# A change to a kernel

A Trainium2 kernel in Tile for eight cores. Each change is traced through the code before it is run; then its result is given, and at the end why.

## The inputs

From the reference program:

~~~python
kernel_name = 'mk_adj_resnorm_d2_adj_r2_fa58e3'
~~~

The reference program's inputs, by name, type and shape, before any split over the cores:

~~~text
x: bfloat16 [128, 128, 128]
adj: bfloat16 [128, 128]
L0_gnn_Wg0: bfloat16 [128, 128]
L0_gnn_bg0: bfloat16 [128]
L0_gnn_Wg1: bfloat16 [128, 128]
L0_gnn_bg1: bfloat16 [128]
L0_gnn_Wih: bfloat16 [4, 512, 128]
L0_gnn_Whh: bfloat16 [4, 512, 128]
L0_gnn_bih: bfloat16 [4, 512]
L0_gnn_bhh: bfloat16 [4, 512]
L1_gnn_W1: bfloat16 [256, 128]
L1_gnn_b1: bfloat16 [256]
L1_gnn_g1: bfloat16 [256]
L1_gnn_be1: bfloat16 [256]
L1_gnn_W2: bfloat16 [128, 256]
L1_gnn_b2: bfloat16 [128]
L1_gnn_g2: bfloat16 [128]
L1_gnn_be2: bfloat16 [128]
~~~

## The kernel

This version passes the check below.

~~~python
import contextlib
import math
import concourse.bass as bass
from concourse import mybir
from concourse.libnrt import (
    PhysicalAddress,
    get_dma_mask_from_physical,
    logical_to_physical_core_id,
)
from concourse.masks import make_identity
BF = mybir.dt.bfloat16
F32 = mybir.dt.float32
I32 = mybir.dt.int32
ALU = mybir.AluOpType
ACTF = mybir.ActivationFunctionType
ENG = mybir.EngineType
AX = mybir.AxisListType
NB = 16
T = 128
D = 128
NROW = NB * T
NTOT = 8 * NROW
EPS = 1e-5
CHUNK = (2, 3, 0, 1)
GW = 256
SKEW = 1
NOP = "nop"
PRE = "pre"
LAG = 2
def input_shard_spec():
    return {"x": (("core_a", "core_b", "hbm"), None, None)}
def _phys(logical, arm):
    return logical_to_physical_core_id(logical, arm.node_id_4, trn_type="TRN2")
def kernel(tc, ins, outs):
    nc = tc.nc
    out = outs[0]
    V, S, P, G = nc.vector, nc.scalar, nc.tensor, nc.gpsimd
    with tc.sbuf_pool(name="const", bufs=1) as cp, tc.sbuf_pool(
        name="work", bufs=4
    ) as wp:
        pools = {}
        stack = contextlib.ExitStack()
        def ptile(nm):
            return pools["a"].tile([128, 2, 512], F32, name=nm, tag="L")
        def btile(nm):
            return pools["b"].tile([128, 512], F32, name=nm, tag="B")
        def mtile(nm):
            return pools["b"].tile([128, 512], F32, name=nm, tag="M", bufs=2)
        adj = cp.tile([128, 128], BF, name="adj")
        xs = [cp.tile([128, 4, D], BF, name=f"xs{k}") for k in range(4)]
        wg = cp.tile([128, 2, 128], BF, name="wg")
        bg = cp.tile([128, 2, 128], BF, name="bg")
        wih = [cp.tile([128, 4, 128], BF, name=f"wih{p}") for p in range(4)]
        whh = [None] + [cp.tile([128, 4, 128], BF, name=f"whh{p}") for p in range(1, 4)]
        bias = cp.tile([128, 4, 4, 128], BF, name="bias")
        w1 = cp.tile([128, 2, 128], BF, name="w1")
        w2 = cp.tile([128, 2, 128], BF, name="w2")
        gb = cp.tile([1, 6, 128], BF, name="gb")
        ones = cp.tile([128, 512], BF, name="ones")
        idf = cp.tile([128, 128], F32, name="idf")
        idb = cp.tile([128, 128], BF, name="idb")
        epsc = cp.tile([128, 1], F32, name="epsc")
        mhalf = cp.tile([128, 4], F32, name="mhalf")
        warm = cp.tile([128, 1], F32, name="warm")
        x_t = ins["x"].rearrange("b t d -> t b d")
        def wload(dst, nm, p):
            nc.sync.dma_start(out=dst[p][:], in_=ins[nm][p, :, :].rearrange("(q j) h -> q j h", j=4))
        nc.sync.dma_start(out=adj[:], in_=ins["adj"][:, :])
        nc.scalar.dma_start(out=xs[0][:], in_=x_t[:, 0:4, :])
        nc.sync.dma_start(out=wg[:, 0, :], in_=ins["L0_gnn_Wg0"][:, :])
        nc.scalar.dma_start(out=xs[1][:], in_=x_t[:, 4:8, :])
        make_identity(nc, idf[:])
        V.memset(epsc[:], EPS)
        V.memset(mhalf[:], -0.5)
        V.memset(bg[:], 0.0)
        V.memset(ones[:], 1.0)
        S.activation(warm[:], epsc[:], ACTF.Sigmoid)
        nc.sync.dma_start(out=bg[0:1, 0, :], in_=ins["L0_gnn_bg0"][:].unsqueeze(0))
        nc.sync.dma_start(out=wg[:, 1, :], in_=ins["L0_gnn_Wg1"][:, :])
        nc.sync.dma_start(out=bg[0:1, 1, :], in_=ins["L0_gnn_bg1"][:].unsqueeze(0))
        wload(wih, "L0_gnn_Wih", 0)
        nc.sync.dma_start(out=xs[2][:], in_=x_t[:, 8:12, :])
        G.memset(bias[:], 0.0)
        for r, nm in ((0, "L0_gnn_bih"), (1, "L0_gnn_bhh")):
            nc.sync.dma_start(
                out=bias[r : r + 1, :, :, :].rearrange("o p g h -> o (p g h)"),
                in_=ins[nm][:, :].flatten().unsqueeze(0),
            )
        nc.sync.dma_start(out=xs[3][:], in_=x_t[:, 12:16, :])
        for p in (1, 2, 3):
            wload(wih, "L0_gnn_Wih", p)
            wload(whh, "L0_gnn_Whh", p)
        nc.sync.dma_start(out=w1[:], in_=ins["L1_gnn_W1"].rearrange("(k p) d -> p k d", p=128))
        nc.sync.dma_start(out=w2[:], in_=ins["L1_gnn_W2"].rearrange("o (k h) -> o k h", k=2))
        nc.sync.dma_start(out=gb[:, 0:2, :], in_=ins["L1_gnn_g1"].rearrange("(o k h) -> o k h", o=1, k=2))
        nc.sync.dma_start(out=gb[:, 2:4, :], in_=ins["L1_gnn_be1"].rearrange("(o k h) -> o k h", o=1, k=2))
        nc.sync.dma_start(out=gb[:, 4, :], in_=ins["L1_gnn_g2"][:].unsqueeze(0))
        nc.sync.dma_start(out=gb[:, 5, :], in_=ins["L1_gnn_be2"][:].unsqueeze(0))
        cen = cp.tile([128, 128], BF, name="cen")
        cen4 = cp.tile([128, 4, 128], BF, name="cen4")
        sel1 = cp.tile([32, 4], F32, name="sel1")
        sel2 = cp.tile([16, 2], F32, name="sel2")
        V.tensor_copy(idb[:], idf[:])
        V.tensor_scalar(cen[:], idf[:], -1.0 / 128, None, ALU.add)
        recv1 = cp.tile([32, 128], F32, name="recv1")
        recv2 = cp.tile([16, 128], F32, name="recv2")
        recv = cp.tile([128, 4, 7, 512], BF, name="recv")
        with tc.collective(
            replica_groups=[list(range(8))],
            shared_outs=[recv1[:], recv2[:], recv[:]],
            sems=6,
        ) as cc:
            pools["a"] = stack.enter_context(tc.psum_pool(name="psa", bufs=4))
            p0 = ptile("p0")
            adjT_ps = p0[:, 0, :].bitcast(BF)[:, 0:128]
            P.transpose(adjT_ps, adj[:], idb[:])
            adjT = cp.tile([128, 128], BF, name="adjT")
            V.tensor_copy(adjT[:], adjT_ps)
            P.matmul(p0[:, 1, 0:128], lhsT=ones[:, 0:128], rhs=adjT[:], start=True, stop=True)
            rsum = cp.tile([128, 128], BF, name="rsum")
            V.tensor_copy(rsum[:], p0[:, 1, 0:128])
            wihT = [cp.tile([128, 4, 128], BF, name=f"wihT{p}") for p in range(4)]
            whhT = [None] + [cp.tile([128, 4, 128], BF, name=f"whhT{p}") for p in range(1, 4)]
            gbias = cp.tile([128, 4], F32, name="gbias")
            w1T = cp.tile([128, 2, 128], BF, name="w1T")
            w2T = cp.tile([128, 2, 128], BF, name="w2T")
            def wtrans(ps, bank, dst, src):
                V.tensor_scalar(src[64:96], src[64:96], 2.0, None, ALU.mult)
                pv = ps[:, bank, :].bitcast(BF)
                for j in range(4):
                    P.transpose(pv[:, j * 128 : (j + 1) * 128], src[:, j, :], idb[:])
                pw = pv[:, 0:512].rearrange("h (j g m) -> h g m j", j=4, g=4)
                dw = dst[:].rearrange("h s (m j) -> h s m j", j=4)
                return (dw, pw)
            def wcopy(dw, pw):
                V.tensor_copy(dw[:, 0:2], pw[:, 2:4])
                V.tensor_copy(dw[:, 2:4], pw[:, 0:2])
            hT = [cp.tile([128, 4, T], BF, name=f"hT{k}") for k in range(4)]
            xc = [cp.tile([128, 4, D], BF, name=f"xc{k}") for k in range(4)]
            x1 = [cp.tile([128, 4, D], BF, name=f"x1_{k}") for k in range(4)]
            z = [cp.tile([128, 2, 512], BF, name=f"z{k}") for k in range(4)]
            bst1 = cp.tile([128, 2, 4, 6], F32, name="bst1")
            ahT = cp.tile([128, 128], BF, name="ahT")
            aff = cp.tile([128, 6], F32, name="aff")
            rsq = 1.0 / math.sqrt(128.0)
            def lstm_step(st, k, p, j, bs):
                nb = len(bs)
                nw = T // p
                N = nb * nw
                win = hT[k][:, bs[0] : bs[0] + nb, 0 : nw * p].rearrange("h b (i p) -> h b i p", p=p)
                src = win[:, :, :, j]
                ns = 3 if j == 0 else 4
                if j == 0:
                    yield PRE
                ps = ptile("pl").rearrange("p a b -> p (a b)")
                def gate(s):
                    return ps[:, s * GW : s * GW + N]
                for s in range(ns):
                    P.matmul(gate(s), lhsT=wihT[p - 1][:, s, :], rhs=src, start=(s % 2 == 0), stop=False)
                    if j == 0 or s > 0:
                        P.matmul(
                            gate(s), lhsT=bias[:, p - 1, CHUNK[s], :], rhs=ones[:, 0:N],
                            start=False, stop=(j == 0 and s in (1, 2)),
                        )
                if j > 0:
                    yield PRE
                    for s in range(4):
                        P.matmul(
                            gate(s), lhsT=whhT[p - 1][:, s, :], rhs=st["h"][:, 0:N], start=False, stop=(s % 2 == 1)
                        )
                gt = wp.tile([128, 4, GW], BF, name="gt", bufs=6)
                pv = ps.rearrange("p (s n) -> p s n", s=4)
                if j == 0:
                    S.activation(gt[:, 0:3, 0:N], pv[:, 0:3, 0:N], ACTF.Sigmoid)
                else:
                    S.activation(gt[:, 0, 0:N], pv[:, 0, 0:N], ACTF.Tanh, bias=gbias[:, p - 1 : p], scale=0.5)
                    S.activation(gt[:, 1:4, 0:N], pv[:, 1:4, 0:N], ACTF.Sigmoid)
                def finish():
                    c = wp.tile([128, GW], BF, name="c", bufs=8)
                    t2 = wp.tile([128, GW], BF, name="t2")
                    if j == 0:
                        V.tensor_scalar(t2[:, 0:N], gt[:, 0, 0:N], 2.0, -1.0, ALU.mult, ALU.add)
                        V.tensor_tensor(c[:, 0:N], t2[:, 0:N], gt[:, 2, 0:N], ALU.mult)
                    else:
                        t1 = wp.tile([128, GW], BF, name="t1")
                        V.tensor_tensor(t2[:, 0:N], gt[:, 0, 0:N], gt[:, 2, 0:N], ALU.mult)
                        V.tensor_tensor(t1[:, 0:N], gt[:, 3, 0:N], st["c"][:, 0:N], ALU.mult)
                        V.tensor_tensor(c[:, 0:N], t1[:, 0:N], t2[:, 0:N], ALU.add)
                    th = wp.tile([128, GW], BF, name="th")
                    S.activation(th[:, 0:N], c[:, 0:N], ACTF.Tanh)
                    if j == p - 1:
                        V.tensor_tensor(
                            src, gt[:, 1, 0:N].rearrange("p (b i) -> p b i", b=nb),
                            th[:, 0:N].rearrange("p (b i) -> p b i", b=nb), ALU.mult,
                        )
                    else:
                        h = wp.tile([128, GW], BF, name="h", bufs=8)
                        V.tensor_tensor(h[:, 0:N], gt[:, 1, 0:N], th[:, 0:N], ALU.mult)
                        st["h"] = h
                    st["c"] = c
                yield finish
            def stream(k):
                fb = [128, 4, 128]
                hv = hT[k][:].rearrange("p b t -> p (b t)")
                ps = ptile("pf")
                for i in range(4):
                    P.matmul(ps[:, 0, i * 128 : (i + 1) * 128], lhsT=xs[k][:, i, :], rhs=adjT[:], start=True, stop=True)
                uT = wp.tile([128, 512], BF, name="uT")
                yield lambda: V.tensor_copy(uT[:], ps[:, 0, :])
                ps2 = ptile("pf2")
                P.matmul(ps2[:, 0, :], lhsT=bg[:, 0, :], rhs=rsum[:].unsqueeze(1).to_broadcast(fb), start=True, stop=False)
                P.matmul(ps2[:, 0, :], lhsT=wg[:, 0, :], rhs=uT[:], start=False, stop=True)
                h0 = wp.tile([128, 512], BF, name="h0")
                yield lambda: S.activation(h0[:], ps2[:, 0, :], ACTF.Relu)
                ps3 = ptile("pf3")
                P.matmul(ps3[:, 0, :], lhsT=ones[:, 0:128], rhs=bg[:, 1, :].unsqueeze(1).to_broadcast(fb), start=True, stop=False)
                for i in range(4):
                    sl = slice(i * 128, (i + 1) * 128)
                    P.matmul(ps3[:, 0, sl], lhsT=h0[:, sl], rhs=wg[:, 1, :], start=False, stop=(i == 3))
                vv = wp.tile([128, 512], BF, name="vv")
                yield lambda: V.tensor_copy(vv[:], ps3[:, 0, :])
                ps4 = ptile("pf4")
                for i in range(4):
                    sl = slice(i * 128, (i + 1) * 128)
                    P.matmul(ps4[:, 0, sl], lhsT=vv[:, sl], rhs=adjT[:], start=True, stop=True)
                def fin():
                    S.activation(hv, ps4[:, 0, :], ACTF.Relu)
                    xm = wp.tile([128, 4], F32, name="xm")
                    V.tensor_reduce(xm[:], xs[k][:], AX.X, ALU.add)
                    G.tensor_scalar(xm[:], xm[:], 1.0 / 128, None, ALU.mult)
                    G.tensor_tensor(xc[k][:], xs[k][:], xm[:].unsqueeze(2).to_broadcast([128, 4, D]), ALU.subtract)
                yield fin
                for h in range(2):
                    yield from lstm_step({}, k, 1, 0, (2 * h, 2 * h + 1))
                for p in (2, 3, 4):
                    st = {}
                    for j in range(p):
                        yield from lstm_step(st, k, p, j, (0, 1, 2, 3))
                py = ptile("py")
                P.matmul(py[:, 0, :], lhsT=idb[:], rhs=xc[k][:], start=True, stop=False)
                for i in range(4):
                    P.matmul(py[:, 0, i * 128 : (i + 1) * 128], lhsT=hT[k][:, i, :], rhs=cen[:], start=False, stop=(i == 3))
                ms = wp.tile([128, 4], F32, name="ms")
                rms = wp.tile([128, 4], F32, name="rms")
                def sumsq():
                    for i in range(4):
                        jk = wp.tile([128, 128], BF, name="jk")
                        S.activation(jk[:], py[:, 0, i * 128 : (i + 1) * 128], ACTF.Square, scale=rsq, accum_out=ms[:, i : i + 1])
                    G.tensor_scalar(ms[:], ms[:], EPS, None, ALU.add)
                    G.tensor_tensor(rms[:], ms[:], mhalf[:], ALU.pow)
                yield sumsq
                if k < 3:
                    yield NOP
                V.tensor_tensor(
                    x1[k][:], py[:, 0, :].rearrange("p (b d) -> p b d", b=4),
                    rms[:].unsqueeze(2).to_broadcast(fb), ALU.mult,
                )
                pa = ptile("pa")
                for i in range(4):
                    P.matmul(pa[:, 0, i * 128 : (i + 1) * 128], lhsT=x1[k][:, i, :], rhs=ahT[:], start=True, stop=True)
                ag = wp.tile([128, 512], BF, name="ag")
                yield lambda: S.activation(ag[:], pa[:, 0, :], ACTF.Copy)
                pz = ptile("pz")
                for q in range(2):
                    P.matmul(pz[:, q, :], lhsT=w1T[:, q, :], rhs=ag[:], start=True, stop=True)
                def zout():
                    for q in range(2):
                        V.bn_stats(bst1[:, q, k, :], pz[:, q, :])
                    S.activation(z[k][:], pz[:], ACTF.Copy)
                yield zout
            def weights():
                V.tensor_scalar(bias[0:2, :, 2, :], bias[0:2, :, 2, :], 2.0, None, ALU.mult)
                ps = ptile("pw0")
                for p in range(4):
                    P.matmul(ps[:, 1, p : p + 1], lhsT=bias[:, p, 2, :], rhs=ones[:, 0:1], start=True, stop=True)
                a0 = wtrans(ps, 0, wihT[0], wih[0])
                def fin0():
                    V.tensor_scalar(gbias[:], ps[:, 1, 0:4], 0.5, None, ALU.mult)
                    wcopy(*a0)
                yield fin0
                for p in (1, 2, 3):
                    ps = ptile("pw")
                    a = wtrans(ps, 0, wihT[p], wih[p])
                    b = wtrans(ps, 1, whhT[p], whh[p])
                    def fin(a=a, b=b):
                        wcopy(*a)
                        wcopy(*b)
                    yield fin
                ps = ptile("pw")
                pb = ps[:, 0, :].bitcast(BF)
                for n, wt in enumerate((w1[:, 0, :], w1[:, 1, :], w2[:, 0, :], w2[:, 1, :])):
                    P.transpose(pb[:, n * 128 : (n + 1) * 128], wt, idb[:])
                def fin():
                    V.tensor_copy(w1T[:].rearrange("p a b -> p (a b)"), pb[:, 0:256])
                    V.tensor_copy(w2T[:].rearrange("p a b -> p (a b)"), pb[:, 256:512])
                yield fin
                for j in range(4):
                    G.tensor_copy(cen4[:, j, :], cen[:])
                for sel, n in ((sel1, 4), (sel2, 2)):
                    V.tensor_reduce(sel[:], idf[0 : 8 * n, 0 : 8 * n].rearrange("p (r n) -> p n r", n=n), AX.X, ALU.add)
                    V.tensor_scalar(sel[:], sel[:], 0.125, None, ALU.mult)
                rs = cp.tile([128, 4], F32, name="rs")
                junk = cp.tile([128, 128], F32, name="junk")
                adi = cp.tile([128, 128], F32, name="adi")
                dg = cp.tile([128, 128], F32, name="dg")
                V.tensor_reduce(rs[:, 0:1], adj[:], AX.X, ALU.add)
                V.tensor_reduce(rs[:, 1:2], adjT[:], AX.X, ALU.add)
                V.tensor_tensor(junk[:], adj[:], idf[:], ALU.mult)
                V.tensor_reduce(rs[:, 2:3], junk[:], AX.X, ALU.add)
                V.tensor_tensor(rs[:, 0:1], rs[:, 0:1], rs[:, 1:2], ALU.add)
                V.tensor_tensor(rs[:, 0:1], rs[:, 0:1], rs[:, 2:3], ALU.subtract)
                G.tensor_tensor(adi[:], adj[:], idf[:], ALU.add)
                dinv = rs[:, 3:4]
                G.tensor_scalar(rs[:, 0:1], rs[:, 0:1], 1.0, None, ALU.add)
                G.tensor_tensor(dinv, rs[:, 0:1], mhalf[:, 0:1], ALU.pow)
                yield lambda: V.tensor_scalar(dg[:], idf[:], dinv, None, ALU.mult)
                p2 = ptile("p2")
                P.matmul(p2[:, 0, 0:128], lhsT=adi[:], rhs=dg[:], start=True, stop=True)
                for n in range(6):
                    P.matmul(p2[:, 1, n : n + 1], lhsT=gb[:, n, :], rhs=ones[0:1, 0:1], start=True, stop=True)
                def fin2():
                    V.tensor_scalar(ahT[:], p2[:, 0, 0:128], dinv, None, ALU.mult)
                    V.tensor_copy(aff[:], p2[:, 1, 0:6])
                yield fin2
            gens = [stream(k) for k in range(4)] + [weights()]
            start = [SKEW * k for k in range(4)] + [2]
            live = [True] * 5
            pend = []
            rnd = 0
            with contextlib.nullcontext():
                cur = [None] * 5
                def flush(k):
                    while any(q == k for q, _ in pend):
                        pend.pop(0)[1]()
                def ahead(k):
                    if live[k] and cur[k] is None:
                        flush(k)
                        cur[k] = next(gens[k], False)
                        live[k] = cur[k] is not False
                while any(live):
                    turn = [k for k in range(5) if live[k] and rnd >= start[k]]
                    for n, k in enumerate(turn):
                        ahead(k)
                        ahead(turn[(n + 1) % len(turn)])
                        if not live[k]:
                            continue
                        fb = next(gens[k]) if cur[k] == PRE else cur[k]
                        cur[k] = None
                        if fb != NOP:
                            pend.append((k, fb))
                        while len(pend) > LAG:
                            pend.pop(0)[1]()
                    rnd += 1
                while pend:
                    pend.pop(0)[1]()
            stack.close()
            pools["b"] = stack.enter_context(tc.psum_pool(name="psb", bufs=6))
            mv1 = cp.tile([128, 2, 2], F32, name="mv1")
            for q in range(2):
                V.bn_aggr(mv1[:, q, :], bst1[:, q, :, :])
            for q in range(2):
                V.scalar_tensor_tensor(
                    mv1[:, q, 1:2], mv1[:, q, 0:1], mv1[:, q, 0:1], mv1[:, q, 1:2], ALU.mult, ALU.add
                )
            pg = mtile("pg")
            P.matmul(pg[0:4, 0:128], lhsT=mv1[:].rearrange("p a b -> p (a b)"), rhs=idf[:], start=True, stop=True)
            st1 = cp.tile([4, 128], F32, name="st1")
            V.tensor_copy(st1[:], pg[0:4, 0:128])
            n1 = cc.remote_dma_broadcast_einops(recv1[:], st1[:], remote_sem=cc.sems[4], repeat="R p f -> S (R p) f")
            x1T = [cp.tile([128, 512], BF, name=f"x1T{k}") for k in range(4)]
            for k in range(4):
                pt = btile("pt")
                pv = pt[:].bitcast(BF)
                for i in range(4):
                    P.transpose(pv[:, i * 128 : (i + 1) * 128], x1[k][:, i, :], idb[:])
                if k % 2:
                    V.tensor_copy(x1T[k][:], pv[:, 0:512])
                else:
                    S.activation(x1T[k][:], pv[:, 0:512], ACTF.Copy)
            def coeffs(mean, ex2, n, nm):
                nm2 = cp.tile([128, n], F32, name=nm + "a")
                std = cp.tile([128, n], F32, name=nm + "c")
                V.scalar_tensor_tensor(nm2[:], mean, -1.0, mean, ALU.mult, ALU.mult)
                V.tensor_tensor(nm2[:], nm2[:], ex2, ALU.add)
                V.tensor_scalar(nm2[:], nm2[:], 0.0, None, ALU.max)
                S.activation(std[:], nm2[:], ACTF.Sqrt, bias=epsc[:])
                V.reciprocal(std[:], std[:])
                return std
            cc.wait_inc(cc.sems[4], n1, acquire=[recv1[:]])
            pr = mtile("pr")
            P.matmul(pr[:, 0:4], lhsT=recv1[:], rhs=sel1[:], start=True, stop=True)
            m1 = cp.tile([128, 2, 2], F32, name="m1")
            V.tensor_copy(m1[:].rearrange("p a b -> p (a b)"), pr[:, 0:4])
            rstd1 = coeffs(m1[:, :, 0], m1[:, :, 1], 2, "bn1")
            sc1 = cp.tile([128, 2], F32, name="sc1")
            sh1 = cp.tile([128, 2], F32, name="sh1")
            ns1 = cp.tile([128, 2], F32, name="ns1")
            V.tensor_tensor(sc1[:], rstd1[:], aff[:, 0:2], ALU.mult)
            V.tensor_tensor(ns1[:], m1[:, :, 0], sc1[:], ALU.mult)
            V.tensor_tensor(sh1[:], aff[:, 2:4], ns1[:], ALU.subtract)
            V.tensor_tensor(ns1[:], ns1[:], aff[:, 2:4], ALU.subtract)
            po = [btile(f"po{k}") for k in range(4)]
            bst = cp.tile([128, 4, 6], F32, name="bst")
            for k in range(4):
                r0 = wp.tile([128, 512], BF, name="r0")
                r1 = wp.tile([128, 512], BF, name="r1")
                S.activation(r0[:], z[k][:, 0, :], ACTF.Relu, bias=sh1[:, 0:1], scale=sc1[:, 0:1])
                V.tensor_scalar(r1[:], z[k][:, 1, :], sc1[:, 1:2], ns1[:, 1:2], ALU.mult, ALU.max)
                pk = po[k][:]
                P.matmul(pk, lhsT=w2T[:, 1, :], rhs=r1[:], start=True, stop=False)
                P.matmul(pk, lhsT=w2T[:, 0, :], rhs=r0[:], start=False, stop=True)
                V.bn_stats(bst[:, k, :], pk)
            mv = cp.tile([128, 2], F32, name="mv")
            V.bn_aggr(mv[:], bst[:])
            st2c = cp.tile([128, 2], F32, name="st2c")
            G.tensor_copy(st2c[:, 0:1], mv[:, 0:1])
            V.scalar_tensor_tensor(st2c[:, 1:2], mv[:, 0:1], mv[:, 0:1], mv[:, 1:2], ALU.mult, ALU.add)
            px = mtile("px")
            P.matmul(px[0:2, 0:128], lhsT=st2c[:], rhs=idf[:], start=True, stop=True)
            st2 = cp.tile([2, 128], F32, name="st2")
            V.tensor_copy(st2[:], px[0:2, 0:128])
            n2 = cc.remote_dma_broadcast_einops(recv2[:], st2[:], remote_sem=cc.sems[5], repeat="R p f -> S (R p) f")
            nml = cp.tile([128, 1], F32, name="nml")
            V.tensor_scalar(nml[:], mv[:, 0:1], -1.0, None, ALU.mult)
            oc = [cp.tile([128, 512], BF, name=f"oc{k}") for k in range(4)]
            for k in range(4):
                pk = po[k][:]
                if k // 2:
                    V.tensor_scalar(oc[k][:], pk, nml[:], None, ALU.add)
                else:
                    S.activation(oc[k][:], pk, ACTF.Identity, bias=nml[:])
            x1v = [t[:].rearrange("p (q j) -> p j q", j=4) for t in x1T]
            ocv = [t[:].rearrange("p (q j) -> p j q", j=4) for t in oc]
            pys = []
            for k in range(4):
                pb = btile("pyo")[:]
                pys.append(pb)
                for j in range(4):
                    P.matmul(pb[:, j * 128 : (j + 1) * 128], lhsT=x1v[k][:, j, :], rhs=idb[:], start=(j == 0), stop=False)
            cc.wait_inc(cc.sems[5], n2, acquire=[recv2[:]])
            P.matmul(px[:, 256:258], lhsT=recv2[:], rhs=sel2[:], start=True, stop=True)
            m2 = cp.tile([128, 2], F32, name="m2")
            V.tensor_copy(m2[:], px[:, 256:258])
            rstd2 = coeffs(m2[:, 0:1], m2[:, 1:2], 1, "bn2")
            sc2 = cp.tile([128, 1], F32, name="sc2")
            dm = cp.tile([128, 1], F32, name="dm")
            dmat = cp.tile([128, 128], BF, name="dmat")
            sh2 = cp.tile([128, 128], BF, name="sh2")
            V.tensor_tensor(dm[:], mv[:, 0:1], m2[:, 0:1], ALU.subtract)
            V.tensor_tensor(sc2[:], rstd2[:], aff[:, 4:5], ALU.mult)
            V.tensor_scalar(dmat[:], cen[:], sc2[:], None, ALU.mult)
            V.scalar_tensor_tensor(dm[:], dm[:], sc2[:], aff[:, 5:6], ALU.mult, ALU.add)
            V.tensor_scalar(sh2[:], ones[:, 0:128], dm[:], None, ALU.mult)
            res = [cp.tile([128, 4, 128], BF, name=f"res{k}") for k in range(4)]
            for k in range(4):
                pb = pys[k]
                for j in range(4):
                    P.matmul(pb[:, j * 128 : (j + 1) * 128], lhsT=ocv[k][:, j, :], rhs=dmat[:], start=False, stop=False)
                P.matmul(pb, lhsT=sh2[:], rhs=cen4[:].rearrange("p a b -> p (a b)"), start=False, stop=True)
                ms = wp.tile([128, 4], F32, name="ms")
                rms = wp.tile([128, 4], F32, name="rms")
                for j in range(4):
                    jk = wp.tile([128, 128], BF, name="jk")
                    S.activation(jk[:], pb[:, j * 128 : (j + 1) * 128], ACTF.Square, scale=rsq, accum_out=ms[:, j : j + 1])
                S.activation(rms[:], ms[:], ACTF.Sqrt, bias=epsc[:])
                V.reciprocal(rms[:], rms[:])
                V.tensor_tensor(
                    res[k][:], pb.rearrange("p (b d) -> p b d", b=4),
                    rms[:].unsqueeze(2).to_broadcast([128, 4, 128]), ALU.mult,
                )
            of = out[:, :, :].flatten().rearrange("(r k q e) -> k q r e", r=8, k=4, q=128)
            for arm in tc.SwitchCoreId([ENG.Pool, ENG.SP], n=256):
                rank = arm.logical % 8
                first = arm.logical - rank
                if rank == 0:
                    cc.wait_entry_barrier(synchronizes=[])
                    inc = sum(
                        bin(get_dma_mask_from_physical(_phys(first + q, arm), arm.pa.phys)).count("1")
                        for q in range(1, 8)
                    )
                    for k in range(4):
                        nc.sync.dma_start(out=of[k, :, 0, :], in_=res[k][:].rearrange("p a b -> p (a b)"))
                        cc.wait_inc(cc.sems[k], inc, acquire=[recv[:, k]])
                        nc.sync.dma_start(out=of[k, :, 1:8, :], in_=recv[:, k])
                else:
                    root = _phys(first, arm)
                    pa = PhysicalAddress.from_phys(root)
                    mask = get_dma_mask_from_physical(arm.pa.phys, root)
                    for k in range(4):
                        cc.remote_dma(
                            recv[:, k, rank - 1, :], res[k][:].rearrange("p a b -> p (a b)"),
                            remote_sem=cc.sems[k], pid=pa.pnc, routing_id=pa.rid, dma_engine_mask=mask,
                        )
        stack.close()
~~~

## The check

Each version is built for the chip and then run in the instruction-level simulator with its race detector on. The run must end, and the outputs must be finite and agree with the reference within bounds. A version can fail by a data race, a semaphore race, a deadlock, NaN or inf, wrong values, a read of memory that it has not written, or a refusal by the build. The simulator fills memory that was never written with NaN and refuses most reads of bytes that still belong to an earlier tile. Tile gives a tile its slot at its first write; tiles of one tag take their slots in the order in which the code first writes them, while other ready work may be reordered; a deadlock over slots is found when the kernel is built. The race detector takes semaphore waits and drains, with what follows from them, as order. Queue order serves between TensorE's matmuls and transposes, except in the row-tile case below; on another engine it does not order a compute instruction's write after an earlier compute instruction's read, whatever the distance. It also counts as data races, when nothing orders them, two engines on one PSUM bank and 32-partition quadrant, reads included; two matmuls from different row tiles of one tiling mode into one bank and quadrant; and two Pool instructions in which different Q7 cores both read or both write the same 16 partitions, the cores being counted from each operand's start partition. A wait on an engine's compute instruction covers its earlier compute instructions. Most reads of SBUF or PSUM bytes last written under another tensor's name are refused, padding included.

## Change 1, to the kernel above

~~~diff
--- before.py
+++ after.py
@@ -69,18 +69,21 @@
         nc.scalar.dma_start(out=xs[0][:], in_=x_t[:, 0:4, :])
         nc.sync.dma_start(out=wg[:, 0, :], in_=ins["L0_gnn_Wg0"][:, :])
         nc.scalar.dma_start(out=xs[1][:], in_=x_t[:, 4:8, :])
-        make_identity(nc, idf[:])
-        V.memset(epsc[:], EPS)
-        V.memset(mhalf[:], -0.5)
-        V.memset(bg[:], 0.0)
-        V.memset(ones[:], 1.0)
-        S.activation(warm[:], epsc[:], ACTF.Sigmoid)
+        cen = cp.tile([128, 128], BF, name="cen")
+        with tc.manual_schedule(engines={ENG.DVE, ENG.Pool, ENG.Activation}):
+            make_identity(nc, idf[:])
+            V.memset(epsc[:], EPS)
+            V.memset(ones[:], 1.0)
+            V.memset(bg[:], 0.0)
+            V.memset(mhalf[:], -0.5)
+            V.tensor_copy(idb[:], idf[:])
+            G.memset(bias[:], 0.0)
+            S.activation(warm[:], epsc[:], ACTF.Sigmoid)
         nc.sync.dma_start(out=bg[0:1, 0, :], in_=ins["L0_gnn_bg0"][:].unsqueeze(0))
         nc.sync.dma_start(out=wg[:, 1, :], in_=ins["L0_gnn_Wg1"][:, :])
         nc.sync.dma_start(out=bg[0:1, 1, :], in_=ins["L0_gnn_bg1"][:].unsqueeze(0))
         wload(wih, "L0_gnn_Wih", 0)
         nc.sync.dma_start(out=xs[2][:], in_=x_t[:, 8:12, :])
-        G.memset(bias[:], 0.0)
         for r, nm in ((0, "L0_gnn_bih"), (1, "L0_gnn_bhh")):
             nc.sync.dma_start(
                 out=bias[r : r + 1, :, :, :].rearrange("o p g h -> o (p g h)"),
@@ -96,12 +99,9 @@
         nc.sync.dma_start(out=gb[:, 2:4, :], in_=ins["L1_gnn_be1"].rearrange("(o k h) -> o k h", o=1, k=2))
         nc.sync.dma_start(out=gb[:, 4, :], in_=ins["L1_gnn_g2"][:].unsqueeze(0))
         nc.sync.dma_start(out=gb[:, 5, :], in_=ins["L1_gnn_be2"][:].unsqueeze(0))
-        cen = cp.tile([128, 128], BF, name="cen")
         cen4 = cp.tile([128, 4, 128], BF, name="cen4")
         sel1 = cp.tile([32, 4], F32, name="sel1")
         sel2 = cp.tile([16, 2], F32, name="sel2")
-        V.tensor_copy(idb[:], idf[:])
-        V.tensor_scalar(cen[:], idf[:], -1.0 / 128, None, ALU.add)
         recv1 = cp.tile([32, 128], F32, name="recv1")
         recv2 = cp.tile([16, 128], F32, name="recv2")
         recv = cp.tile([128, 4, 7, 512], BF, name="recv")
@@ -199,40 +199,45 @@
                         st["h"] = h
                     st["c"] = c
                 yield finish
+            def front(k, h):
+                fb = [128, 2, 128]
+                ps = ptile("pf").rearrange("p a (c n) -> p (a c) n", c=2)
+                for i in range(2):
+                    P.matmul(
+                        ps[:, 0, i * 128 : (i + 1) * 128], lhsT=xs[k][:, 2 * h + i, :], rhs=adjT[:],
+                        start=(i == 0), stop=(i == 1),
+                    )
+                uT = wp.tile([128, 256], BF, name="uT")
+                yield lambda: V.tensor_copy(uT[:], ps[:, 0, :])
+                P.matmul(ps[:, 1, :], lhsT=bg[:, 0, :], rhs=rsum[:].unsqueeze(1).to_broadcast(fb), start=True, stop=False)
+                P.matmul(ps[:, 1, :], lhsT=wg[:, 0, :], rhs=uT[:], start=False, stop=True)
+                h0 = wp.tile([128, 256], BF, name="h0")
+                yield lambda: S.activation(h0[:], ps[:, 1, :], ACTF.Relu)
+                P.matmul(ps[:, 2, :], lhsT=ones[:, 0:128], rhs=bg[:, 1, :].unsqueeze(1).to_broadcast(fb), start=True, stop=False)
+                for i in range(2):
+                    sl = slice(i * 128, (i + 1) * 128)
+                    P.matmul(ps[:, 2, sl], lhsT=h0[:, sl], rhs=wg[:, 1, :], start=False, stop=(i == 1))
+                vv = wp.tile([128, 256], BF, name="vv")
+                yield lambda: V.tensor_copy(vv[:], ps[:, 2, :])
+                for i in range(2):
+                    sl = slice(i * 128, (i + 1) * 128)
+                    P.matmul(ps[:, 3, sl], lhsT=vv[:, sl], rhs=adjT[:], start=(i == 0), stop=(i == 1))
+                hv = hT[k][:, 2 * h : 2 * h + 2, :].rearrange("p b t -> p (b t)")
+                yield lambda: S.activation(hv, ps[:, 3, :], ACTF.Relu)
             def stream(k):
                 fb = [128, 4, 128]
-                hv = hT[k][:].rearrange("p b t -> p (b t)")
-                ps = ptile("pf")
-                for i in range(4):
-                    P.matmul(ps[:, 0, i * 128 : (i + 1) * 128], lhsT=xs[k][:, i, :], rhs=adjT[:], start=True, stop=True)
-                uT = wp.tile([128, 512], BF, name="uT")
-                yield lambda: V.tensor_copy(uT[:], ps[:, 0, :])
-                ps2 = ptile("pf2")
-                P.matmul(ps2[:, 0, :], lhsT=bg[:, 0, :], rhs=rsum[:].unsqueeze(1).to_broadcast(fb), start=True, stop=False)
-                P.matmul(ps2[:, 0, :], lhsT=wg[:, 0, :], rhs=uT[:], start=False, stop=True)
-                h0 = wp.tile([128, 512], BF, name="h0")
-                yield lambda: S.activation(h0[:], ps2[:, 0, :], ACTF.Relu)
-                ps3 = ptile("pf3")
-                P.matmul(ps3[:, 0, :], lhsT=ones[:, 0:128], rhs=bg[:, 1, :].unsqueeze(1).to_broadcast(fb), start=True, stop=False)
-                for i in range(4):
-                    sl = slice(i * 128, (i + 1) * 128)
-                    P.matmul(ps3[:, 0, sl], lhsT=h0[:, sl], rhs=wg[:, 1, :], start=False, stop=(i == 3))
-                vv = wp.tile([128, 512], BF, name="vv")
-                yield lambda: V.tensor_copy(vv[:], ps3[:, 0, :])
-                ps4 = ptile("pf4")
-                for i in range(4):
-                    sl = slice(i * 128, (i + 1) * 128)
-                    P.matmul(ps4[:, 0, sl], lhsT=vv[:, sl], rhs=adjT[:], start=True, stop=True)
-                def fin():
-                    S.activation(hv, ps4[:, 0, :], ACTF.Relu)
-                    xm = wp.tile([128, 4], F32, name="xm")
-                    V.tensor_reduce(xm[:], xs[k][:], AX.X, ALU.add)
-                    G.tensor_scalar(xm[:], xm[:], 1.0 / 128, None, ALU.mult)
-                    G.tensor_tensor(xc[k][:], xs[k][:], xm[:].unsqueeze(2).to_broadcast([128, 4, D]), ALU.subtract)
-                yield fin
+                halves = [front(k, h) for h in range(2)]
+                for _ in range(4):
+                    for f in halves:
+                        yield next(f)
                 for h in range(2):
                     yield from lstm_step({}, k, 1, 0, (2 * h, 2 * h + 1))
                 for p in (2, 3, 4):
+                    if p == 3:
+                        xm = wp.tile([128, 4], F32, name="xm")
+                        V.tensor_reduce(xm[:], xs[k][:], AX.X, ALU.add)
+                        G.tensor_scalar(xm[:], xm[:], 1.0 / 128, None, ALU.mult)
+                        G.tensor_tensor(xc[k][:], xs[k][:], xm[:].unsqueeze(2).to_broadcast([128, 4, D]), ALU.subtract)
                     st = {}
                     for j in range(p):
                         yield from lstm_step(st, k, p, j, (0, 1, 2, 3))
@@ -269,15 +274,19 @@
                     S.activation(z[k][:], pz[:], ACTF.Copy)
                 yield zout
             def weights():
-                V.tensor_scalar(bias[0:2, :, 2, :], bias[0:2, :, 2, :], 2.0, None, ALU.mult)
                 ps = ptile("pw0")
-                for p in range(4):
-                    P.matmul(ps[:, 1, p : p + 1], lhsT=bias[:, p, 2, :], rhs=ones[:, 0:1], start=True, stop=True)
                 a0 = wtrans(ps, 0, wihT[0], wih[0])
                 def fin0():
-                    V.tensor_scalar(gbias[:], ps[:, 1, 0:4], 0.5, None, ALU.mult)
-                    wcopy(*a0)
+                    for d, p0_, p1_ in ((0, 2, 4), (2, 0, 2)):
+                        S.activation(a0[0][:, d : d + 2], a0[1][:, p0_:p1_], ACTF.Copy)
                 yield fin0
+                V.tensor_scalar(bias[0:2, :, 2, :], bias[0:2, :, 2, :], 2.0, None, ALU.mult)
+                for _ in range(3):
+                    yield NOP
+                pgb = ptile("pgb")
+                for p in range(4):
+                    P.matmul(pgb[:, 0, p : p + 1], lhsT=bias[:, p, 2, :], rhs=ones[:, 0:1], start=True, stop=True)
+                yield lambda: V.tensor_scalar(gbias[:], pgb[:, 0, 0:4], 0.5, None, ALU.mult)
                 for p in (1, 2, 3):
                     ps = ptile("pw")
                     a = wtrans(ps, 0, wihT[p], wih[p])
@@ -286,6 +295,8 @@
                         wcopy(*a)
                         wcopy(*b)
                     yield fin
+                    for _ in range(3):
+                        yield NOP
                 ps = ptile("pw")
                 pb = ps[:, 0, :].bitcast(BF)
                 for n, wt in enumerate((w1[:, 0, :], w1[:, 1, :], w2[:, 0, :], w2[:, 1, :])):
@@ -294,6 +305,7 @@
                     V.tensor_copy(w1T[:].rearrange("p a b -> p (a b)"), pb[:, 0:256])
                     V.tensor_copy(w2T[:].rearrange("p a b -> p (a b)"), pb[:, 256:512])
                 yield fin
+                V.tensor_scalar(cen[:], idf[:], -1.0 / 128, None, ALU.add)
                 for j in range(4):
                     G.tensor_copy(cen4[:, j, :], cen[:])
                 for sel, n in ((sel1, 4), (sel2, 2)):
@@ -323,7 +335,7 @@
                     V.tensor_copy(aff[:], p2[:, 1, 0:6])
                 yield fin2
             gens = [stream(k) for k in range(4)] + [weights()]
-            start = [SKEW * k for k in range(4)] + [2]
+            start = [SKEW * k for k in range(4)] + [3]
             live = [True] * 5
             pend = []
             rnd = 0
~~~

### Trace

1. The hunks in order:
 - Prologue: the memsets, `make_identity`, the `idb` copy, the `bias` memset and the warm-up activation move into `tc.manual_schedule`. `cen` is declared earlier.
 - Prologue tail: the writes of `idb` and `cen` leave this place.
 - `front(k, h)`: half-width front end in one "L" tile of four 256-column chunks. Chunks 0 and 1 are in bank 0, chunks 2 and 3 in bank 1.
 - `stream`: eight front yields instead of four. `xm` and `xc` move to just before p == 3.
 - `weights`: the `wihT[0]` copy goes to ScalarE. The `gbias` matmuls get their own tile "pgb" after three NOPs. Three NOPs follow each of the p = 1, 2, 3 copies.
 - `cen` is written in `weights`, after the `w1T`/`w2T` copies. The start round of `weights` goes from 2 to 3.

2. Prologue. `idb` is written after `idf` inside the block, and its first reader is the transpose of `adj`. `bias` is zeroed before the two DMAs that fill rows 0 and 1. `bg` is zeroed before its row DMAs, and `epsc` before the warm-up. Every moved write still precedes its readers in the text, and `mhalf` and `ones` keep theirs. Nothing here is lost except `cen`, taken up in step 7.

3. Do the shared banks of `front` lose a partial sum? Chunk 0 has start at i = 0 only. That start clears the bank's bits, so i = 1 finds clear bits on its columns and overwrites. The start of chunk 1 clears the bits of bank 0 but not the data, as the Trainium skill's PSUM page says, and chunk 0 is already complete. Chunk 1 adds wg·uT onto its own bias product, with the bits set in between. Chunk 2 covers 256 columns with the bias and then adds two 128-column pieces. Chunk 3 repeats chunk 0's form. The chain uT, h0, vv orders each evacuation before the next chunk's matmuls. The values hold.

4. Operands of the new copies. `S.activation(a0[0][:, d : d + 2], a0[1][:, p0_:p1_], ACTF.Copy)` reads bf16 from PSUM and writes SBUF, which ScalarE may do. The pairs (0, 2, 4) and (2, 0, 2) give destination 0:2 from source 2:4 and destination 2:4 from source 0:2, as in `wcopy`. `xm` and `xc` are written before p == 3, and `xc` is read only at `py`. These agree.

5. The round counter. A turn consumes exactly one yield: `ahead` does nothing while `cur[k]` is set, and a NOP takes the turn without filling `pend`. PRE and its finish share a turn, because `fb = next(gens[k]) if cur[k] == PRE else cur[k]`. For j = 0 the `yield PRE` stands before `ptile("pl")`, so those matmuls are traced in the turn itself. Stream 0 starts at round 0:
 - front: 4 × 2 = 8 yields, rounds 0 to 7;
 - p = 1: two halves, rounds 8 and 9;
 - p = 2: rounds 10 and 11;
 - p = 3: rounds 12, 13 and 14;
 - p = 4: rounds 15 to 18;
 - `py` after that, at round 19, its code run by the look-ahead at the end of round 18.
 
 `weights` is last in each turn list and starts at round 3:
 - fin0: round 3;
 - NOPs: 4, 5, 6;
 - gbias: 7;
 - index p = 1 copy: 8, NOPs 9 to 11;
 - index p = 2 copy: 12, NOPs 13 to 15;
 - index p = 3 copy: 16, NOPs 17 to 19;
 - w1T/w2T copy: 20;
 - the code with `cen`: round 21, reached by look-ahead.

6. Does each weight copy come before its first reader?
 - `wihT[0]`: appended in round 3, popped within two later appends, read in round 8. This closes.
 - `gbias`: appended in round 7, read at p = 2, j = 1, in round 11. This closes.
 - `wihT[1]` and `whhT[1]`: appended in round 8 by the last turn, popped in round 9, `wihT[1]` read in round 10 and `whhT[1]` in round 11. This closes.
 - `wihT[2]`: stream 0 reads `lhsT=wihT[p - 1][:, s, :]` with p = 3 in round 12, turn 0. The closure with `wcopy(*a)` is appended in round 12, turn 4, and runs in round 13. The read is therefore written four turns before the first write, and nothing else writes `wihT[2]`.
 - `wihT[3]`: read in round 15, appended in round 16. The same fault.
 
 In the version before, `weights` ran rounds 2, 3, 4, 5 without NOPs, and stream 0 needed index 2 only at round 8, so the copies came well ahead.

7. `cen`: `lhsT=hT[k][:, i, :], rhs=cen[:]` for stream 0 is traced at the end of round 18, while `V.tensor_scalar(cen[:], ...)` is traced in round 21. The removed prologue line was the only other writer. Stream 1, one round later, also reads it too early.

8. Can the scheduler mend this? Dependencies come from the access history in the order the code writes. A matmul traced before any writer has no producer to depend on, and the later copy can only be ordered after it as a write after read. The bytes of `wihT[2]` have therefore not been written under that name when TensorE loads them. A schedule that happened to reorder the copy first would contradict that recorded order.

9. Weighing. The front end, the new copies and the prologue appear sound. The faults are the reads of `wihT[2]`, `wihT[3]` and `cen` before their first writes, certain by the turn count and independent of timing. The earliest met is `wihT[2]` at round 12, a tile with no written content at all. The likely form is a refusal as unwritten memory; NaN carried onward is the lesser alternative, and a build complaint about a tile without a slot is another.

Verdict before the run: it reads memory that it has not written, or goes out of bounds (chance of passing: 4 in 100).

### Result

The version read memory that it had not written, or went out of bounds.

~~~text
concourse.bass_interp.WorkerFailure: Worker process crashed during simulation: 1 (exit code 1), 2 (exit code 1), 3 (exit code 1), 4 (exit code 1), 5 (exit code 1), 6 (exit code 1), 7 (exit code 1), 8 (exit code 1)
Worker 1 raised RuntimeError: Attempt to read data for sbuf tensor wihT2_184 (id: 41) accessed memory that's uninitialized
(The other workers' errors are in this exception's `raised`, and on stderr.)
~~~

## Trying a fix

Step 6 found it: worker 1's `wihT2_184` is `wihT[2]`, read in round 12 while its copy runs in round 13. Steps 6 and 7 give `wihT[3]` and `cen` the same slip. One NOP per weight copy advances all three, and also late `ahT`, while keeping some spacing.

~~~diff
--- before.py
+++ after.py
@@ -296,6 +296,5 @@
                         wcopy(*b)
                     yield fin
-                    for _ in range(3):
-                        yield NOP
+                    yield NOP
                 ps = ptile("pw")
                 pb = ps[:, 0, :].bitcast(BF)
~~~

Copies are appended in rounds 8, 10 and 12 and run by turn 1 of the next round, before the reads in rounds 10, 12 and 15. `cen` is traced in round 15, before round 18; `fin2` is appended in round 16, so `ahT` precedes its read at the end of round 20. Two NOPs would run index 2 after turn 0 of round 12. The remaining risk is a slot deadlock or a race hidden so far. Chance of passing: 86 in 100.

The patched version passed the check.

The run confirms that one NOP after each copy passes the check; the patched version was not run on a chip. It cures the fault: every copy now precedes its reader. It gives up six NOPs of spacing, two after each of three copies. By count (not run), removing the three NOPs before `ptile("pgb")` instead would also serve. The try's claim about `ahT` rests on a count alone, since no run reported it.

## Why change 1 failed

Tile takes dependencies from the accesses in the order in which the code writes them, so a read written before its first writer has nothing to wait for. Each yield of `weights`, a NOP included, takes one round, and the closure of a copy runs one round after it is appended. In the kernel before, `weights` had no NOPs: index 2 was appended in round 4 and read in round 8. A chip would be harmed too: it would multiply by whatever SBUF held (not run).

The trace in hindsight. The forecast was right; the round count of step 6 decided it. Steps 3 and 6 have a false statement. Step 3, "orders each evacuation before the next chunk's matmuls": the opening matmul of chunk 1 reads `bg` and `rsum`, not `uT`, so the chain covers only the `wg` matmul; Tile's same-bank tracking orders the opening one. Chunk 2's opening matmul reads `ones` and `bg`, so the chain does not cover it either, but it writes the other bank. Step 6, "four turns before the first write": that is the distance to the append; the closure runs at the second turn of round 13, six turns after the read. The verdict is unchanged.

The result settles step 9's doubt about form: a refusal of uninitialized memory.

Step 9's list of faults is short by three, by count and not run. `whhT[2]` is read in the first turn of round 13 and written in its second. `whhT[3]` is read in round 16 and written in 17. `ahT` is read at the end of round 20, while `fin2` is appended in round 22. The fault of `cen` (step 7) is sound by count, also not run. In the patched version `whhT[2]` is written in round 11, `whhT[3]` in 13, `cen` in 15 and `ahT` in 17, each before its read.

To carry over. When a change adds filler turns to a hand-interleaved producer generator or lengthens or shortens its consumers, count rounds for every tile and check that its first write is traced before its first read, counting both the lag of pending closures and the look-ahead that traces some code before its turn.
